# A change to a kernel

A Trainium2 kernel in raw Bass. Each change is traced through the code before it is run; then its result is given, and at the end why.

## The inputs

From the reference program:

~~~python
kernel_name = 'mk_audio_tower_d1_tok_aud1d768_r4_af593a'
~~~

The reference program's inputs, by name, type and shape:

~~~text
x: float32 [4, 120000]
L0_tok_cw0: float32 [128, 1, 10]
L0_tok_cb0: float32 [128]
L0_tok_gw0: float32 [128]
L0_tok_gb0: float32 [128]
L0_tok_cw1: float32 [128, 128, 3]
L0_tok_cb1: float32 [128]
L0_tok_gw1: float32 [128]
L0_tok_gb1: float32 [128]
L0_tok_cw2: float32 [128, 128, 3]
L0_tok_cb2: float32 [128]
L0_tok_gw2: float32 [128]
L0_tok_gb2: float32 [128]
L0_tok_cw3: float32 [128, 128, 3]
L0_tok_cb3: float32 [128]
L0_tok_gw3: float32 [128]
L0_tok_gb3: float32 [128]
L0_tok_cw4: float32 [128, 128, 3]
L0_tok_cb4: float32 [128]
L0_tok_gw4: float32 [128]
L0_tok_gb4: float32 [128]
L0_tok_cw5: float32 [128, 128, 2]
L0_tok_cb5: float32 [128]
L0_tok_gw5: float32 [128]
L0_tok_gb5: float32 [128]
L0_tok_pw: float32 [192, 128]
L0_tok_pb: float32 [192]
L0_attn_W_Q: float32 [12, 192, 64]
L0_attn_b_Q: float32 [12, 64]
L0_attn_W_K: float32 [12, 192, 64]
L0_attn_b_K: float32 [12, 64]
L0_attn_W_V: float32 [12, 192, 64]
L0_attn_b_V: float32 [12, 64]
L0_attn_W_O: float32 [12, 64, 192]
L0_attn_b_O: float32 [192]
L0_ffn_gate_w: float32 [192, 8]
L0_ffn_gate_b: float32 [8]
L0_ffn_w1: float32 [8, 192, 768]
L0_ffn_b1: float32 [8, 768]
L0_ffn_w2: float32 [8, 768, 192]
L0_ffn_b2: float32 [8, 192]
~~~

## The kernel

This version passes the check below. Parts that the changes do not touch are left out, as marked.

~~~python
from contextlib import ExitStack
import numpy as np
import concourse.bass as bass
from concourse import mybir
BATCH, SAMPLES = 4, 120000
COLS, PITCH = 125, 126
ROWS = [192, 96, 48, 24, 12, 6]
CONV_LAYERS, CH, GROUP = 6, 128, 4
TAPS0, STRIDE0 = 10, 5
PER_COL = SAMPLES // COLS
SUB, NBLK = 6, 32
WIN = STRIDE0 * (SUB - 1) + TAPS0
WSCALE = 64.0
BLK_STEP = SUB * STRIDE0
D, HEADS, DH, EXPERTS, FF = 192, 12, 64, 8, 768
D1 = D - 128
PAIRS = HEADS // 2
TOK = ROWS[5] * COLS
SEQ = TOK - 1
# ... lines 20 to 28 left out
SCALE = DH ** -0.5
MASKED = -1.0e5
ACT_ENGINE, DVE_ENGINE = "act", "dve"
# ... lines 32 to 35 left out
def tower_jobs():
    jobs = []
# ... lines 38 to 56 left out
    jobs += [("xtr", (0,), (DVE_ENGINE,)), ("xtr", (1,), (ACT_ENGINE,)), ("xtr", (2,), (DVE_ENGINE,))]
    jobs += [("q", (), (ACT_ENGINE,)), ("k", (), (ACT_ENGINE,)), ("v", (), (ACT_ENGINE,))]
    jobs += [("s", (k,), (ACT_ENGINE,)) for k in range(2)]
    return jobs
PROBS = 3
Z_AT = TT * 128
TILE_ORDER = (0, 4, 1, 5, 2, 3)
STEPS = 2 * TT
def pair_jobs(last):
    jobs = []
    for k in range(STEPS):
        ahead = k + 2
        if ahead < STEPS:
            jobs.append(("s", (ahead,), (ACT_ENGINE,)))
        elif ahead == STEPS + 1 and not last:
            jobs.append(("s", (STEPS,), (ACT_ENGINE,)))
        if k in (TT - 1, TT) and not last:
            jobs.append(("q" if k == TT - 1 else "k", (), (ACT_ENGINE,)))
        jobs.append(("pt", (k,), (DVE_ENGINE, ACT_ENGINE) if TILE_ORDER[k % TT] >= 4 else (DVE_ENGINE,)))
        if k:
            jobs.append(("z", (k - 1,), (ACT_ENGINE,)))
    if not last:
        jobs.append(("s", (STEPS + 1,), (ACT_ENGINE,)))
    jobs.append(("z", (STEPS - 1,), (ACT_ENGINE,)))
    if not last:
        jobs.append(("v", (), (ACT_ENGINE,)))
    jobs.append(("zt", (), (DVE_ENGINE,)))
    return jobs
def samples_jobs():
    return [("xt", (0,), (DVE_ENGINE,)), ("xt", (1,), (DVE_ENGINE,)), ("gram", (), (DVE_ENGINE,)),
            ("taps", (), (DVE_ENGINE,)), ("chan", (), (DVE_ENGINE,)), ("group", (0,), (DVE_ENGINE,))]
def post_jobs():
    jobs = [("wo", (0,), (DVE_ENGINE,)), ("wo", (1,), (DVE_ENGINE,))]
    xt0, xt1, gram, taps, chan, group = samples_jobs()
    jobs += [xt0, xt1, gram, ("tr", (0,), (DVE_ENGINE,)), ("tr", (1,), (ACT_ENGINE,)), taps,
# ... lines 92 to 99 stand in the diff
        POST: post_jobs()}
def ring_length(phase):
    return sum(job[0] != "z" for job in JOBS[phase])
while (ring_length(TOWER) + ring_length(LAST_PAIR) + ring_length(POST)) % 4:
    JOBS[POST].append(("pad", (), (DVE_ENGINE,)))
assert ring_length(SETUP) % 4 == 0 and ring_length(PAIR) % 4 == 0
PHASES = (SETUP, TOWER, PAIR, LAST_PAIR, POST)
def ring_positions(phase):
    positions, r, of_pt = [], 0, {}
    for kind, args, _ in JOBS[phase]:
        if kind == "z":
            positions.append(of_pt[args])
            continue
# ... lines 113 to 117 left out
RING = {f: ring_positions(f) for f in PHASES}
RING0 = {SETUP: 0, TOWER: 0, PAIR: ring_length(TOWER), LAST_PAIR: ring_length(TOWER),
# ... lines 120 to 122 left out
def readers(phase, engine):
    return sum(engine in job[2] for job in JOBS[phase])
# ... lines 125 to 127 left out
COUNTS = {
    "ps_full": tuple(len(JOBS[f]) for f in PHASES),
    "act_freed": tuple(readers(f, ACT_ENGINE) for f in PHASES),
    "dve_freed": tuple(readers(f, DVE_ENGINE) for f in PHASES),
    "x_loaded": (32, 32, 0, 0, 0),
    "var_ready": (1, CONV_LAYERS - 1 + LN_PARTS, 0, 0, 2),
    "rstd_ready": (1, CONV_LAYERS - 1 + LN_PARTS, 0, 0, 2),
# ... lines 135 to 167 left out
def at(sem, phase, k, b=None, pr=None):
    setup, *each = COUNTS[sem]
# ... lines 170 to 182 left out
    for n, (kind, args, who) in enumerate(JOBS[phase]):
        if ACT_ENGINE not in who:
# ... lines 185 to 202 left out
    before = sum(len(NORM_CHUNKS[i]) for i in range(1, layer))
    edge = 0
    for n, rows in enumerate(NORM_CHUNKS[layer]):
# ... lines 206 to 218 left out
def audio_tower(nc, ins, out):
# ... lines 220 to 223 left out
    with ctx:
        def sb(name, shape, dt=fp32):
            return ctx.enter_context(nc.sbuf_tensor(name, shape, dt))
        def sem(name):
            return ctx.enter_context(nc.semaphore(name))
        ident = sb("ident", [128, 128])
        ident_h = sb("ident_h", [128, 128], fp16)
        ident_b = sb("ident_b", [128, 128], bf16)
        causal_b = sb("causal_b", [128, 128], bf16)
        group_avg = sb("group_avg", [128, 128])
        cwt = [None] + [sb(f"cwt{l}", [CH, 2, 2 if l == 5 else 3, CH], fp16) for l in range(1, CONV_LAYERS)]
        cw0t = sb("cw0t", [3 * WIN, SUB, CH], fp16)
# ... lines 236 to 238 left out
        gram = sb("gram", [WIN, WIN + 1])
        tap_sums = sb("tap_sums", [TAPS0, TAPS0 + 1])
        quad = sb("quad", [CH, TAPS0])
        ones_col = sb("ones_col", [128, 1])
        wscale_col = sb("wscale_col", [128, 1])
        carry = sb("carry", [128, 2])
        pwt = sb("pwt", [CH, D])
        channel_par = sb("channel_par", [CH, 3, CONV_LAYERS])
# ... lines 247 to 252 left out
        bqkv = sb("bqkv", [128, 3, PAIRS])
# ... lines 254 to 259 left out
        before = sb("before", [128, 128])
# ... lines 261 to 294 left out
        xa = sb("xa", [PITCH, PER_COL + BLK_STEP + 2])
        xstack = sb("xstack", [PITCH, NBLK, 3 * WIN], fp16)
# ... lines 297 to 344 left out
        assert cursor[0] >= attention_end
# ... lines 346 to 360 left out
        assert cursor[0] <= heads_first
# ... lines 362 to 365 left out
        for _ in range(2):
# ... lines 367 to 373 left out
        assert cursor[0] <= ARENA - EXPERTS * (FF + PAIRS * D + D), cursor[0]
        ps = ctx.enter_context(nc.psum_tensor("ps", [128, 8 * 512], fp32))
        def slot(n):
            return ps[:, (n % 4) * 1024:(n % 4 + 1) * 1024]
        def bank(n, i):
            return ps[:, (n % 4) * 1024 + 512 * i:(n % 4) * 1024 + 512 * i + 512]
# ... lines 380 to 385 stand in the diff
        cw0_stacked = sem("cw0_stacked")
        q_bias_scaled = sem("q_bias_scaled")
        experts_loaded = sem("experts_loaded")
        moe_consts = sem("moe_consts")
        tiles_ready = sem("tiles_ready")
        xtile_loaded = [sem(f"xtile_loaded_{par}") for par in range(2)]
        rest_loaded = [sem(f"rest_loaded_{par}") for par in range(2)]
        scatter_begun = [sem(f"scatter_begun_{par}") for par in range(2)]
        out_scattered = [sem(f"out_scattered_{par}") for par in range(2)]
# ... lines 395 to 400 stand in the diff
        def wait(eng, name, phase, k, b=None, pr=None):
            assert at(name, phase, k, 0, 0) > 0, (name, phase, k)
            eng.wait_ge(S[name], at(name, phase, k, b, pr))
        def first_layer_rows(a, piece):
            j, i = piece // 3, piece % 3
            rows = a[:, 24 * j * PITCH:24 * (j + 1) * PITCH].rearrange("p (k m c) -> p m k c", m=SUB, c=PITCH)
            return rows[:, 2 * i:2 * i + 2, :, :]
        def split_views(layer, piece):
            if layer == 0:
                src = stage[:, piece % STAGES, :].rearrange("p (m k c) -> p m k c", m=2, c=PITCH)
                return src, first_layer_rows(hs[0][0], piece), first_layer_rows(hs[0][1], piece)
# ... lines 412 to 418 stand in the diff
                sp.dma_start(dst, src, allow_slow_non_contiguous=True).then_inc(loaded, 16)
                n_dmas[loaded] += 1
# ... lines 421 to 431 stand in the diff
            load(bo_b[:, :], ins["L0_attn_b_O"].partition_broadcast(128))
            load(gate_b[:, :], ins["L0_ffn_gate_b"].partition_broadcast(128))
# ... lines 434 to 443 stand in the diff
                    for buf, rows in ((wqkv0, (0, 128)), (wqkv1[0:D1], (128, D)), (wqkv1[D1:128], (128, D))):
                        if isinstance(pr, int):
                            src = w[pr, rows[0]:rows[1], :, :]
                        else:
                            src = w[bass.ds(pr, 1), rows[0]:rows[1], :, :].rearrange("a d h m -> (a d) h m")
                        sp.dma_start(buf[:, n, :].rearrange("p (h m) -> p h m", h=2), src
                                     ).then_inc(S["w_loaded"], 16)
            def stack_heads(phase, b, pr=None):
                for hh in range(2):
                    if hh == 1 and phase == PAIR:
                        wait(sp, "ps_full", phase, job_index(phase, "s", (STEPS - 1,)) + 1, b, pr)
                    rows = slice(DH * hh, DH * hh + DH)
                    halves = [slice(DH * part, DH * part + DH) for part in range(2)]
                    if hh == 0:
                        wait(sp, "q_split", phase, 1, b, pr)
                    for part in range(2):
                        sp.dma_start(q_stack[halves[part], hh, :], q_parts[rows, part, :]
                                     ).then_inc(S[f"head{hh}_stacked"], 16)
                    if hh == 0:
                        wait(sp, "parts_ready", phase, 1, b, pr)
                    for part in range(2):
                        sp.dma_start(k_stack[halves[part], hh, :, :], k_parts[rows, :, :]
                                     ).then_inc(S[f"head{hh}_stacked"], 16)
            load_pair(0)
            sp.wait_ge(pads_ready, 3)
# ... lines 469 to 484 left out
            def load_experts(some):
                for e in some:
                    sp.dma_start(w1b[0:D1, e, :], ins["L0_ffn_w1"][e, 128:D, :]).then_inc(experts_loaded, 16)
# ... lines 488 to 493 left out
            sp.dma_start(w1b[D1:D1 + 1, :, :], ins["L0_ffn_b1"].unsqueeze(0)).then_inc(experts_loaded, 16)
            sp.dma_start(b2[0:1, :, :], ins["L0_ffn_b2"].unsqueeze(0)).then_inc(experts_loaded, 16)
# ... lines 496 to 500 left out
            wait(sp, "ps_full", LAST_PAIR, len(JOBS[LAST_PAIR]), b)
            for e in range(EXPERTS):
                sp.dma_start(w1a[:, e, :], ins["L0_ffn_w1"][e, 0:128, :]).then_inc(experts_loaded, 16)
            wait(sp, "ends_ready", MOE, 0)
            for e in range(EXPERTS):
                end = sp.value_load(ends[0:1, e:e + 1], min_val=REGION * e, max_val=REGION * e + BATCH * SEQ)
                sp.dma_start(slot_dram[bass.ds(end, 128), :], empty_slot[:, :]).then_inc(slots_cleared, 16)
# ... lines 508 to 510 left out
            def load_x(i, par, first=False):
# ... lines 512 to 514 left out
                sp.dma_start(xtile[par], slot_dram[bass.ds(row_of(j), 128), 0:D]).then_inc(xtile_loaded[par], 16)
            def load_rest(i, par, first=False):
# ... lines 517 to 520 left out
                sp.dma_start(rest[par], slot_dram[bass.ds(row_of(j), 128), D:ROW]).then_inc(rest_loaded[par], 16)
# ... lines 522 to 541 left out
        @block.gpsimd
        def _(pool):
            steps = [0]
            def const(ins_, wait_last=True):
                steps[0] += 1
                ins_.then_inc(consts_ready, 1)
# ... lines 548 to 557 stand in the diff
            const(g.memset(group_avg[:, :], 1.0 / GROUP))
            const(g.affine_select(out=group_avg[:, :], in_=group_avg[:, :], compare_op=ALU.is_ge, fill=0.0,
                                  base=0, pattern=[[-GROUP, 128 // GROUP], [0, GROUP]], channel_multiplier=1))
            const(g.affine_select(out=group_avg[:, :], in_=group_avg[:, :], compare_op=ALU.is_ge, fill=0.0,
                                  base=GROUP - 1, pattern=[[GROUP, 128 // GROUP], [0, GROUP]],
                                  channel_multiplier=-1))
# ... lines 564 to 570 stand in the diff
            const(g.affine_select(out=before[:, :], in_=before[:, :], compare_op=ALU.is_gt, fill=0.0, base=0,
                                  pattern=[[1, 128]], channel_multiplier=-1))
            const(g.memset(segment[:, :, :], 1.0))
            const(g.memset(segment[:, :, 0:1], 0.0))
            for first in (region_first, taken):
                const(g.iota(first[:, :], pattern=[[REGION, EXPERTS]], base=0, channel_multiplier=0,
                             allow_small_or_imprecise_dtypes=True))
            const(g.iota(token_no[:, :], pattern=[[128, TT]], base=0, channel_multiplier=1,
                         allow_small_or_imprecise_dtypes=True))
            const(g.iota(edges[:, :], pattern=[[128, TILES]], base=0, channel_multiplier=0,
                         allow_small_or_imprecise_dtypes=True))
            const(g.iota(tile_ids[:, :], pattern=[[1, 32]], base=0, channel_multiplier=0,
                         allow_small_or_imprecise_dtypes=True))
# ... lines 584 to 595 stand in the diff
                    wait(pool, "ps_full", phase, job_index(phase, "v", ()) + 1, b, pr)
                times = wscale_col[:, :].unsqueeze(2).to_broadcast([128, 3, 128])
                g.tensor_tensor(w0_parts[:, 0, :, :], wqkv0[:, :, :], times, ALU.mult)
                g.tensor_tensor(w1_high[:, :, :], wqkv1[:, :, :], times, ALU.mult)
                g.tensor_tensor(wqkv0[:, :, :], wqkv0[:, :, :], times, ALU.mult)
                g.tensor_tensor(wqkv1[:, :, :], wqkv1[:, :, :], times, ALU.mult).then_inc(S["w_step"], 1)
# ... lines 602 to 605 left out
            def group_rstd(phase, k, b=None):
                wait(pool, "var_ready", phase, k, b)
                g.tensor_tensor(tmp[:, 2:3], tmp[:, 1:2], neg_half[:, 0:1], ALU.pow).then_inc(S["rstd_ready"], 1)
            def split_next(b, pr):
                wait(pool, "head1_stacked", PAIR, 0, b, pr)
                once = ones_col[:, :].to_broadcast([128, TOK])
                for kind, full, parts in (("q", q_full, q_parts), ("k", k_full, k_parts)):
                    wait(pool, "act_freed", PAIR, freed(PAIR, ACT_ENGINE, job_index(PAIR, kind, ())), b, pr)
                    g.tensor_tensor(parts[:, 0, :], full, once, ALU.mult).then_inc(S[f"{kind}_high"], 1)
# ... lines 615 to 626 stand in the diff
                load_samples((b + 1) & (BATCH - 1))
                for n in range(1, CONV_LAYERS):
                    group_rstd(TOWER, n, b)
                for p in range(LN_PARTS):
                    two = slice(2 * p, 2 * p + 2)
                    wait(pool, "var_ready", TOWER, CONV_LAYERS + p, b)
# ... lines 633 to 640 left out
                group_rstd(POST, 2, b)
                wait(pool, "slots_ready", POST, 1, b)
                g.tensor_tensor(carry[:, 0:1], ones_col[:, :], ones_col[:, :], ALU.mult
                                ).then_inc(S["scatters_begun"], 1)
                for t in range(TT):
                    rows = SEQ - 128 * (TT - 1) if t == TT - 1 else 128
                    pool.indirect_dma_start(out=slot_dram,
                                            out_offset=bass.IndirectOffsetOnAxis(ap=slots[0:rows, t:t + 1], axis=0),
                                            in_=token_rows[0:rows, t, :], in_offset=None
                                            ).then_inc(S["scattered"], 16)
                wait(pool, "scattered", POST, 16 * TT, b)
                g.tensor_tensor(carry[:, 1:2], ones_col[:, :], ones_col[:, :], ALU.mult).then_inc(S["rows_free"], 1)
            wait(pool, "ps_full", MOE, 0)
            wait(pool, "rows_free", MOE, 0)
            steps[0] = 0
            def moe_const(ins_):
                steps[0] += 1
                ins_.then_inc(moe_consts, 1)
                pool.wait_ge(moe_consts, steps[0])
# ... lines 660 to 678 left out
        def _(act):
            a = nc.scalar
            def jobs_of(phase):
                for n in ACT_ORDER[phase]:
                    kind, args, who = JOBS[phase][n]
                    yield slot_of(phase, n), n, kind, args
            for g, n, kind, args in jobs_of(SETUP):
                wait(act, "ps_full", SETUP, n + 1)
                if kind == "cw0t":
                    src = bank(g, 0).bitcast(fp16)[0:3 * WIN, 0:SUB * CH].rearrange("p (m c) -> p m c", m=SUB)
                    a.activation(cw0f[:, :], bank(g, 1)[0:TAPS0, 0:CH], ACT.Copy)
                    a.activation(cw0t[:, :, :], src, ACT.Copy).then_inc(S["act_freed"], 1)
                elif kind == "pwt":
                    a.activation(pwt[:, :], bank(g, 0)[:, 0:D], ACT.Copy).then_inc(S["act_freed"], 1)
# ... lines 693 to 710 left out
            def attention_job(phase, g, n, kind, args, b, pr=None):
# ... lines 712 to 751 left out
                else:
                    assert kind == "z"
                    (k,) = args
                    i, hh = TILE_ORDER[k % TT], k // TT
# ... lines 756 to 759 left out
            act.wait_ge(params_loaded, 16 * n_dmas[params_loaded])
            act.wait_ge(q_bias_scaled, 1)
            with act.Fori(0, BATCH) as b:
                layer = 0
                for g, n, kind, args in jobs_of(TOWER):
                    if kind == "conv":
# ... lines 766 to 769 left out
                        rows = cut[0]
# ... lines 771 to 829 left out
        def _(dve):
            v = nc.vector
            state = {"phase": SETUP, "n": 0, "b": None, "pr": None}
# ... lines 833 to 836 left out
                ins_.then_inc(S["dve_step"], 1)
                dve.wait_ge(S["dve_step"], at("dve_step", state["phase"], state["n"], state["b"], state["pr"]))
            def carry_wait():
                v.memset(spare[:, 3:4], 0.0)
            def leave():
                index = PHASES.index(state["phase"])
# ... lines 843 to 849 stand in the diff
            v.memset(logits[:, :, :], 0.0).then_inc(pads_ready, 1)
            v.memset(lnmv[:, :, :], 0.0).then_inc(pads_ready, 1)
            v.memset(w1_low[D1:128, :, :], 0.0).then_inc(pads_ready, 1)
            dve.wait_ge(pads_ready, 7)
            dve.wait_ge(weights_loaded, 16 * n_dmas[weights_loaded])
            step(v.tensor_scalar(cw0s[:, :], cw0n[:, :], WSCALE, None, ALU.mult))
            for m in range(SUB):
                o = STRIDE0 * m
                last = v.tensor_copy(cw0pad[:, m, o:o + TAPS0], cw0s[:, :])
            step(last)
            for m in range(SUB):
                o = STRIDE0 * m
                v.tensor_copy(cw0pad[:, m, WIN + o:WIN + o + TAPS0], cw0pad[:, m, o:o + TAPS0])
# ... lines 863 to 873 stand in the diff
                v.scalar_tensor_tensor(out=cwt[l][:, 1, :, :], in0=src, scalar=WSCALE, in1=cwt[l][:, 0, :, :],
                                       op0=ALU.mult, op1=ALU.subtract).then_inc(S["dve_freed"], 1)
            def group_stats(layer, pieces, b):
                step(last_bn[0])
                carry_wait()
                step(v.bn_aggr(mv[:, :], bn[:, 0:pieces, :].rearrange("p n s -> p (n s)")))
                step(v.tensor_tensor(ms[:, 0:1], mv[:, 0:1], channel_par[:, 0, layer:layer + 1], ALU.add))
                v.scalar_tensor_tensor(out=ms[:, 1:2], in0=ms[:, 0:1], scalar=ms[:, 0:1], in1=mv[:, 1:2],
                                       op0=ALU.mult, op1=ALU.add).then_inc(S["channel_stats"], 1)
            def group_affine(phase, layer, g, n, b=None):
# ... lines 884 to 886 left out
                dve.wait_ge(S["dve_freed"], at("dve_freed", phase, freed(phase, DVE_ENGINE, n), b))
                step(v.scalar_tensor_tensor(out=tmp[:, 0:1], in0=gm[:, 0:1], scalar=gm[:, 0:1], in1=gm[:, 1:2],
                                            op0=ALU.mult, op1=ALU.subtract))
                v.tensor_scalar(tmp[:, 1:2], tmp[:, 0:1], -1.0, EPS, ALU.mult, ALU.add
                                ).then_inc(S["var_ready"], 1)
                step(v.tensor_tensor(tmp[:, 3:4], channel_par[:, 0, layer:layer + 1], gm[:, 0:1], ALU.subtract))
                wait(dve, "rstd_ready", phase, {SETUP: 1, TOWER: layer, POST: 2}[phase], b)
                scale = affine[:, 0:1] if layer else tmp[:, 0:1]
                step(v.tensor_tensor(scale, tmp[:, 2:3], channel_par[:, 1, layer:layer + 1], ALU.mult))
                if layer == 0:
                    v.tensor_scalar(affine[:, 0:1], scale, 1.0 / WSCALE, None, ALU.mult)
                v.scalar_tensor_tensor(out=affine[:, 1:2], in0=tmp[:, 3:4], scalar=scale,
                                       in1=channel_par[:, 2, layer:layer + 1], op0=ALU.mult, op1=ALU.add
# ... lines 900 to 931 left out
            def scaled_part(p, b):
                two = slice(2 * p, 2 * p + 2)
                wait(dve, "rstd_ready", TOWER, CONV_LAYERS + p, b)
                v.scalar_tensor_tensor(out=lnb[:, two], in0=lnmv[:, two, 0], scalar=-1.0, in1=lnr[:, two],
                                       op0=ALU.mult, op1=ALU.mult).then_inc(S["ln_scaled"], 1)
# ... lines 937 to 973 left out
            def attention_job(phase, n, kind, args, b, pr=None):
                g = slot_of(phase, n)
                wait(dve, "ps_full", phase, n + 1, b, pr)
                if kind in ("q", "k"):
                    wait(dve, "act_freed", phase, freed(phase, ACT_ENGINE, n), b, pr)
# ... lines 979 to 1003 left out
            def split_samples(phase, b=None):
                wait(dve, "x_loaded", phase, 32 if phase == SETUP else 0, b)
                main = xa[:, 0:PER_COL].rearrange("p (n k) -> p n k", k=BLK_STEP)
                tail = xa[:, BLK_STEP:BLK_STEP + PER_COL].rearrange("p (n k) -> p n k", k=BLK_STEP)[:, :, 0:WIN - BLK_STEP]
                v.tensor_copy(xstack[:, :, 0:BLK_STEP], main)
                step(v.tensor_copy(xstack[:, :, BLK_STEP:WIN], tail))
                v.tensor_tensor(xstack[:, :, WIN:WIN + BLK_STEP], main, xstack[:, :, 0:BLK_STEP], ALU.subtract)
                v.tensor_tensor(xstack[:, :, WIN + BLK_STEP:2 * WIN], tail, xstack[:, :, BLK_STEP:WIN], ALU.subtract)
                v.tensor_copy(xstack[:, :, 2 * WIN:3 * WIN], xstack[:, :, 0:WIN]).then_inc(S["x_split"], 1)
            def samples_job(phase, n, b=None):
                kind, args, _ = JOBS[phase][n]
# ... lines 1015 to 1022 left out
                elif kind in ("gram", "taps"):
                    wait(dve, "ps_full", phase, n + 1, b)
                    dst, m = (gram, WIN) if kind == "gram" else (tap_sums, TAPS0)
                    v.tensor_copy(dst[:, 0:m], bank(g, 0)[0:m, 0:m])
                    v.tensor_copy(dst[:, m:m + 1], bank(g, 1)[0:m, 0:1]).then_inc(S["dve_freed"], 1)
                elif kind == "chan":
                    wait(dve, "ps_full", phase, n + 1, b)
                    count = float(COLS * ROWS[0] - 1)
                    bias = channel_par[:, 0, 0:1]
                    v.tensor_scalar(ms[:, 0:1], bank(g, 0)[:, TAPS0:TAPS0 + 1], 1.0 / count, bias, ALU.mult,
                                    ALU.add)
                    v.tensor_tensor(quad[:, :], bank(g, 0)[:, 0:TAPS0], cw0n[:, :], ALU.mult
                                    ).then_inc(S["dve_freed"], 1)
                    dve.wait_ge(S["dve_freed"], at("dve_freed", phase, freed(phase, DVE_ENGINE, n), b))
                    step(v.reduce_sum(mv[:, 0:1], quad[:, :], AX.X))
                    step(v.scalar_tensor_tensor(out=tmp[:, 0:1], in0=ms[:, 0:1], scalar=2.0, in1=bias,
                                                op0=ALU.mult, op1=ALU.subtract))
                    step(v.tensor_tensor(tmp[:, 1:2], tmp[:, 0:1], bias, ALU.mult))
                    v.scalar_tensor_tensor(out=ms[:, 1:2], in0=mv[:, 0:1], scalar=1.0 / count,
                                           in1=tmp[:, 1:2], op0=ALU.mult, op1=ALU.add
                                           ).then_inc(S["channel_stats"], 1)
# ... lines 1044 to 1058 stand in the diff
                    if kind == "conv0":
                        if (24 * args[0], args[1]) == (FIRST_OVER_ROWS, 0):
                            wait(dve, "rows_free", TOWER, 0, b)
                        wait(dve, "act_freed", TOWER, freed(TOWER, ACT_ENGINE, n), b)
                        split((0, 3 * args[0] + args[1]), b)
                    elif kind == "group":
# ... lines 1065 to 1068 left out
                        if 1 <= layer <= 4:
                            r = 0
                            for c, rows in enumerate(NORM_CHUNKS[layer]):
                                wait(dve, "norm_done", TOWER, norm_chunk_of(layer, r), b)
                                split((layer, c), b)
                                r += rows
# ... lines 1075 to 1077 left out
                    elif kind == "conv":
# ... lines 1079 to 1082 left out
                        wait(dve, "act_freed", TOWER, freed(TOWER, ACT_ENGINE, n), b)
                        rows = ys[layer].rearrange("p (r c) -> p r c", c=PITCH)
                        for c in cut:
                            if r + c == ROWS[layer]:
                                v.bn_stats(bn[:, pieces, :], rows[:, r:r + c - 1, 0:COLS])
                                last_bn[0] = v.bn_stats(bn[:, pieces + 1, :], rows[:, r + c - 1, 0:COLS - 1])
                                pieces += 2
                            else:
                                last_bn[0] = v.bn_stats(bn[:, pieces, :], rows[:, r:r + c, 0:COLS])
                                pieces += 1
                            r += c
                    elif kind == "embed":
# ... lines 1095 to 1105 left out
                        dve.wait_ge(S["dve_freed"], at("dve_freed", TOWER, freed(TOWER, DVE_ENGINE, n), b))
# ... lines 1107 to 1139 left out
                for n, (kind, args, who) in enumerate(JOBS[POST]):
# ... lines 1141 to 1147 left out
                    if kind == "wo":
                        take_token_rows(g, args[0], lambda i, k, m: h[0:m, i, :] if k == 1 else h[:, i:i + 2, :])
                        dve.wait_ge(S["dve_freed"], at("dve_freed", POST, freed(POST, DVE_ENGINE, n), b))
# ... lines 1151 to 1159 left out
                    elif kind == "gate":
# ... lines 1161 to 1165 left out
                        dve.wait_ge(S["dve_freed"], at("dve_freed", POST, freed(POST, DVE_ENGINE, n), b))
# ... lines 1167 to 1177 left out
                    elif kind == "rank":
# ... lines 1179 to 1182 left out
                        dve.wait_ge(S["dve_freed"], at("dve_freed", POST, freed(POST, DVE_ENGINE, n), b))
# ... lines 1184 to 1255 left out
        def _(pe):
            t = nc.tensor
            def slot_free(phase, n, b=None, pr=None):
                if phase in (PAIR, LAST_PAIR):
# ... lines 1260 to 1262 left out
                    jobs = [m for m, position in enumerate(RING[of]) if position == r]
# ... lines 1264 to 1284 left out
            def samples_job(phase, n, b=None):
                kind, args, _ = JOBS[phase][n]
# ... lines 1287 to 1290 left out
                if kind == "xt":
                    if args[0] == 0:
                        wait(pe, "x_split", phase, 2 if phase == SETUP else 1, b)
                    half = NBLK // 2
                    for i in range(half):
                        dst = bank(g, i // 8).bitcast(fp16)[0:3 * WIN, (i % 8) * PITCH:(i % 8 + 1) * PITCH]
                        last = t.transpose(dst, xstack[:, half * args[0] + i, :], ident_h[0:PITCH, 0:PITCH])
                elif kind == "gram":
                    for k in range(NBLK - 1):
                        x = xa[0:COLS, BLK_STEP * k:BLK_STEP * k + WIN]
                        flags = dict(start=k == 0, stop=k == NBLK - 2)
                        t.matmul(bank(g, 0)[0:WIN, 0:WIN], x, x, **flags)
                        last = t.matmul(bank(g, 1)[0:WIN, 0:1], x, ones_col[0:COLS, :], **flags)
                elif kind == "taps":
                    wait(pe, "dve_freed", phase, freed(phase, DVE_ENGINE, before(n)), b)
                    carry_wait(g)
                    for m in range(SUB):
                        o = STRIDE0 * m
                        flags = dict(start=m == 0, stop=False)
                        pick_ = ident[0:WIN, o:o + TAPS0]
                        t.matmul(bank(g, 0)[0:TAPS0, 0:TAPS0], pick_, gram[:, o:o + TAPS0], **flags)
                        t.matmul(bank(g, 1)[0:TAPS0, 0:1], pick_, gram[:, WIN:WIN + 1], **flags)
                    for m in range(SUB):
                        o = BLK_STEP * (NBLK - 1) + STRIDE0 * m
                        cols = COLS - 1 if m == SUB - 1 else COLS
                        flags = dict(start=False, stop=m == SUB - 1)
                        x = xa[0:cols, o:o + TAPS0]
                        t.matmul(bank(g, 0)[0:TAPS0, 0:TAPS0], x, x, **flags)
                        last = t.matmul(bank(g, 1)[0:TAPS0, 0:1], x, ones_col[0:cols, :], **flags)
                elif kind == "chan":
                    wait(pe, "dve_freed", phase, freed(phase, DVE_ENGINE, before(n)), b)
                    last = t.matmul(bank(g, 0)[:, 0:TAPS0 + 1], cw0f[:, :], tap_sums[:, :], start=True, stop=True)
                else:
                    assert kind == "group"
# ... lines 1325 to 1335 stand in the diff
                    continue
                if kind == "cwt":
                    (l,) = args
                    taps = 2 if l == 5 else 3
                    w = cwn[l].rearrange("p (i k) -> p k i", k=taps)
                    for k in range(taps):
                        last = t.transpose(bank(n, 0)[:, k * CH:(k + 1) * CH], w[:, k, :], ident[:, :])
                elif kind == "cw0t":
                    pe.wait_ge(cw0_stacked, 1)
                    dst = bank(n, 0).bitcast(fp16)
                    t.transpose(bank(n, 1)[0:TAPS0, 0:CH], cw0n[:, :], ident[:, :])
                    for m in range(SUB):
                        last = t.transpose(dst[0:3 * WIN, m * CH:(m + 1) * CH], cw0pad[:, m, :], ident_h[:, :])
                elif kind == "pwt":
                    t.transpose(bank(n, 0)[:, 0:128], pwn[:, 0, :], ident[:, :])
                    last = t.transpose(bank(n, 0)[:, 128:D], pwn[0:D1, 1, :], ident[0:D1, 0:D1])
                else:
                    last = t.transpose(bank(n, 0)[:, 0:128], ident[:, :], ident[:, :])
                last.then_inc(S["ps_full"], 1)
            def token_transposes(g, part):
                for i in range(TT):
                    m = tile_rows(i)
                    if part == 0:
                        last = t.transpose(slot(g)[:, 128 * i:128 * i + m], xn[0:m, i, 0:128], ident[0:m, 0:m])
                    else:
                        last = t.transpose(slot(g)[0:D1, 128 * i:128 * i + m], xn[0:m, i, 128:D], ident[0:m, 0:m])
# ... lines 1362 to 1367 left out
            def attention_job(phase, n, kind, args, b, pr=None):
# ... lines 1369 to 1371 left out
                if kind in ("q", "k"):
                    if kind == "q":
                        wait(pe, "w_split", phase, 0, b, pr)
                    if kind == "q" and phase == TOWER:
                        keep_busy(g, 3)
                        wait(pe, "dve_freed", TOWER, freed(TOWER, DVE_ENGINE, n - 1), b)
                        wait(pe, "act_freed", TOWER, freed(TOWER, ACT_ENGINE, n - 1), b)
# ... lines 1379 to 1392 left out
                elif kind == "s":
                    (k,) = args
                    i, hh = TILE_ORDER[k % TT], k % STEPS // TT
# ... lines 1396 to 1409 left out
                    for lo in range(0, end, 512):
                        hi = min(lo + 512, end)
                        diagonal = lo <= 128 * i < hi
                        for a, (q, keys) in enumerate(terms):
                            last = t.matmul(slot(g)[0:m, lo:hi], q, keys[:, lo:hi], start=a == 0,
                                            stop=a == len(terms) - 1 and not diagonal)
                        if diagonal:
                            last = t.matmul(slot(g)[0:m, 128 * i:end], ident_b[0:m, 0:m], causal_b[0:m, 0:m],
                                            start=False, stop=True)
                elif kind == "pt":
# ... lines 1420 to 1423 left out
                    for c in range(i + 1):
                        kk = tile_rows(c)
                        last = t.transpose(slot(g)[0:kk, 128 * c:128 * c + m],
                                           prob[k % PROBS][0:m, 128 * c:128 * c + kk], ident[0:m, 0:m])
                elif kind == "z":
                    (k,) = args
                    i, hh = TILE_ORDER[k % TT], k // TT
# ... lines 1431 to 1434 left out
                    wait(pe, "dve_freed", phase, freed(phase, DVE_ENGINE, done), b, pr)
                    if i >= 4:
                        wait(pe, "act_freed", phase, freed(phase, ACT_ENGINE, done), b, pr)
                    for c in range(i + 1):
                        kk = tile_rows(c)
                        last = t.matmul(slot(g)[0:m, Z_AT:Z_AT + DH], probt[k % 2][0:kk, c, 0:m],
                                        vt[0:kk, c, DH * hh:DH * hh + DH], start=c == 0, stop=c == i)
                else:
                    assert kind == "zt"
                    done = job_index(phase, "z", (STEPS - 1,))
                    wait(pe, "act_freed", phase, freed(phase, ACT_ENGINE, done), b, pr)
                    for i in range(TT):
# ... lines 1447 to 1453 stand in the diff
                    if kind in ("q", "k", "v", "s"):
                        attention_job(TOWER, n, kind, args, b)
                        continue
                    slot_free(TOWER, n, b)
                    if kind == "conv0":
                        j, i = args
                        for k in range(2):
                            last = t.matmul(bank(g, k)[:, 0:4 * PITCH], cw0t[:, 2 * i + k, :],
                                            xt[:, 4 * j:4 * j + 4, :].rearrange("p k c -> p (k c)"),
                                            start=True, stop=True)
                    elif kind == "group":
# ... lines 1465 to 1467 left out
                    elif kind == "conv":
# ... lines 1469 to 1471 left out
                        taps = 2 if layer == 5 else 3
                        parts = [a.rearrange("p (r c) -> p r c", c=PITCH) for a in hs[layer - 1]]
                        terms = [(tap, w, 0) for tap in range(taps) for w in (0, 1)]
                        terms += [(tap, 0, 1) for tap in range(taps)]
                        for k, c in enumerate(cut):
                            need = 2 * (r + c) - 2 + taps - 1
# ... lines 1478 to 1482 left out
                            for tap, w, x in terms:
# ... lines 1484 to 1486 left out
                                last = t.matmul(bank(g, k)[:, 0:c * PITCH].rearrange("p (r c) -> p r c", c=PITCH),
                                                cwt[layer][:, w, tap, :], parts[x][:, f:f + 2 * c - 1:2, :],
                                                start=(tap, w, x) == terms[0], stop=(tap, w, x) == terms[-1])
                            r += c
                    elif kind == "embed":
# ... lines 1492 to 1495 left out
                        for q, i in enumerate((2 * args[0], 2 * args[0] + 1)):
                            m = tile_rows(i)
                            last = t.matmul(bank(g, 0)[0:m, q * D:(q + 1) * D],
                                            h5t[:, 128 * i:128 * i + m], pwt[:, :], start=True, stop=True)
                    else:
                        assert kind == "xtr"
# ... lines 1502 to 1506 left out
                        for i in range(TT):
                            m = tile_rows(i)
                            last = t.transpose(bank(g, 0).bitcast(fp16)[:, 128 * i:128 * i + m],
                                               xn_operand[args[0]][0:m, i, :], ident_h[0:m, 0:m])
                    last.then_inc(S["ps_full"], 1)
                with pe.Fori(0, PAIRS - 1) as pr:
                    for n, (kind, args, who) in enumerate(JOBS[PAIR]):
                        attention_job(PAIR, n, kind, args, b, pr)
                for n, (kind, args, who) in enumerate(JOBS[LAST_PAIR]):
                    attention_job(LAST_PAIR, n, kind, args, b)
                for n, (kind, args, who) in enumerate(JOBS[POST]):
                    g = slot_of(POST, n)
                    if (kind, args) != ("tr", (1,)):
                        slot_free(POST, n, b)
                    if (kind, args) == ("tr", (0,)):
                        slot_free(POST, n + 1, b)
                    if kind in ("xt", "gram", "taps", "chan", "group"):
# ... lines 1524 to 1529 stand in the diff
                            for a in range(PAIRS):
                                last = t.matmul(bank(g, q // 2)[0:m, (q % 2) * D:(q % 2 + 1) * D],
                                                zt[:, a, 128 * i:128 * i + m], wo[:, a, :], start=a == 0,
                                                stop=a == PAIRS - 1)
                    elif kind == "tr":
# ... lines 1535 to 1537 left out
                    elif kind == "gate":
                        wait(pe, "dve_freed", POST, freed(POST, DVE_ENGINE, job_index(POST, "tr", (0,))), b)
                        wait(pe, "act_freed", POST, freed(POST, ACT_ENGINE, job_index(POST, "tr", (1,))), b)
# ... lines 1541 to 1550 left out
                    else:
                        last = t.transpose(bank(g, 0)[:, 0:128], ident[:, :], ident[:, :])
# ... lines 1553 to 1557 left out
            def make_xt(i, par):
                pe.wait_ge(xtile_loaded[par], i * 16 + 16)
                t.transpose(bank(0, par)[:, 0:128], xtile[par][:, 0:128], ident[:, :])
                t.transpose(bank(0, par)[0:D1, 128:256], xtile[par][:, 128:D], ident[:, :]).then_inc(xt_full, 1)
# ... lines 1562 to 1626 left out
    arrays, args = {}, {}
# ... lines 1628 to 1630 left out
        args[name] = nc.dram_tensor(f"in_{name}", a.shape, mybir.dt.from_np(a.dtype), kind="ExternalInput").ap()
# ... lines 1632 to 1635 left out
~~~

## The check

Each version is built for the chip and then run in the instruction-level simulator with its race detector on. The run must end, and the outputs must be finite and agree with the reference within bounds. A version can fail by a data race, a semaphore race, a deadlock, NaN or inf, wrong values, a read of memory that it has not written, or a refusal by the build. The simulator fills memory that was never written with NaN and refuses most reads of bytes that still belong to an earlier tile.

## Change 1, to the kernel above

~~~diff
--- before.py
+++ after.py
@@ -92,8 +92,10 @@
              chan, ("gate", (), (DVE_ENGINE,)), group, ("rank", (), (DVE_ENGINE,))]
     return jobs
 def setup_jobs():
-    jobs = [("cwt", (l,), (DVE_ENGINE,)) for l in range(1, CONV_LAYERS)]
-    jobs += [("cw0t", (), (ACT_ENGINE,)), ("pwt", (), (ACT_ENGINE,))] + samples_jobs()
+    xt0, xt1, gram, taps, chan, group = samples_jobs()
+    cwt = [None] + [("cwt", (l,), (DVE_ENGINE,)) for l in range(1, CONV_LAYERS)]
+    jobs = [cwt[1], cwt[2], cwt[3], ("cw0t", (), (ACT_ENGINE,)), gram, xt0, taps, chan, xt1, group,
+            ("pwt", (), (ACT_ENGINE,)), cwt[4], cwt[5]]
     return jobs + [("pad", (), (ACT_ENGINE,))] * (-len(jobs) % 4)
 SETUP, TOWER, PAIR, LAST_PAIR, POST, MOE = range(6)
 JOBS = {SETUP: setup_jobs(), TOWER: tower_jobs(), PAIR: pair_jobs(False), LAST_PAIR: pair_jobs(True),
@@ -380,6 +382,7 @@
         S = {name: sem(name) for name in COUNTS}
         consts_ready = sem("consts_ready")
         weights_loaded = sem("weights_loaded")
+        first_loaded = sem("first_loaded")
         params_loaded = sem("params_loaded")
         slots_cleared = sem("slots_cleared")
         pads_ready = sem("pads_ready")
@@ -395,6 +398,7 @@
         xt_full, hid_full, hidt_full, y_full = sem("xt_full"), sem("hid_full"), sem("hidt_full"), sem("y_full")
         xt_taken, hid_taken, y_taken = sem("xt_taken"), sem("hid_taken"), sem("y_taken")
         hidt_taken_dve, hidt_taken_act = sem("hidt_taken_dve"), sem("hidt_taken_act")
+        WARM_CONSTS, FIRST_CONSTS = 2, 5
         N_CONSTS = 26
         N_MOE_CONSTS = 2
         block = ctx.enter_context(nc.Block())
@@ -412,7 +416,7 @@
             r = sum(NORM_CHUNKS[layer][:piece])
             cut = slice(r * PITCH, (r + NORM_CHUNKS[layer][piece]) * PITCH)
             return ys[layer][:, cut], hs[layer][0][:, cut], hs[layer][1][:, cut]
-        n_dmas = {weights_loaded: 0, params_loaded: 0}
+        n_dmas = {weights_loaded: 0, first_loaded: 0, params_loaded: 0}
         @block.sync
         def _(sp):
             def load(dst, src, loaded=params_loaded):
@@ -421,11 +425,17 @@
             def col(a):
                 return a.rearrange("(p a) -> p a", a=1)
             load(cw0n[:, :], ins["L0_tok_cw0"].rearrange("o i k -> o (i k)"), weights_loaded)
+            for n, name in enumerate(("cb", "gw", "gb")):
+                load(channel_par[:, n, 0:1], col(ins[f"L0_tok_{name}0"]), first_loaded)
             for l in range(1, CONV_LAYERS):
                 load(cwn[l], ins[f"L0_tok_cw{l}"].rearrange("o i k -> o (i k)"), weights_loaded)
             load(pwn[:, 0, :], ins["L0_tok_pw"][0:128, :], weights_loaded)
             load(pwn[0:D1, 1, :], ins["L0_tok_pw"][128:D, :], weights_loaded)
-            for l in range(CONV_LAYERS):
+            for n, name in enumerate("QKV"):
+                for hh in range(2):
+                    load(bqkv[DH * hh:DH * hh + DH, n, :],
+                         ins[f"L0_attn_b_{name}"].rearrange("(a h) m -> h m a", h=2)[hh, :, :], first_loaded)
+            for l in range(1, CONV_LAYERS):
                 for n, name in enumerate(("cb", "gw", "gb")):
                     load(channel_par[:, n, l:l + 1], col(ins[f"L0_tok_{name}{l}"]))
             load(pb_b[:, :], ins["L0_tok_pb"].partition_broadcast(128))
@@ -434,10 +444,6 @@
             load(gw0[:, :], ins["L0_ffn_gate_w"][0:128, :])
             load(gw1[:, :], ins["L0_ffn_gate_w"][128:D, :])
             load(wo[:, :, :], ins["L0_attn_W_O"].rearrange("(a h) m d -> (h m) a d", h=2))
-            for n, name in enumerate("QKV"):
-                for hh in range(2):
-                    load(bqkv[DH * hh:DH * hh + DH, n, :],
-                         ins[f"L0_attn_b_{name}"].rearrange("(a h) m -> h m a", h=2)[hh, :, :])
             def load_pair(pr):
                 for n, name in enumerate("QKV"):
                     w = ins[f"L0_attn_W_{name}"].rearrange("(a h) d m -> a d h m", h=2)
@@ -548,10 +554,28 @@
                 if wait_last:
                     pool.wait_ge(consts_ready, steps[0])
             g = nc.gpsimd
-            for m in (ident, ident_h, ident_b):
+            def identity(m):
                 const(g.memset(m[:, :], 0.0))
                 const(g.affine_select(out=m[:, :], in_=m[:, :], compare_op=ALU.not_equal, fill=1.0, base=0,
                                       pattern=[[-1, 128]], channel_multiplier=1))
+            def load_samples(b):
+                x = ins["x"][b:b + 1, :] if isinstance(b, int) else ins["x"][bass.ds(b, 1), :]
+                rows = x.rearrange("a (p n) -> (a p) n", n=PER_COL)
+                pool.dma_start(xa[0:COLS, 0:PER_COL], rows).then_inc(S["x_loaded"], 16)
+                pool.dma_start(xa[0:COLS - 1, PER_COL:PER_COL + STRIDE0], rows[1:COLS, 0:STRIDE0]
+                               ).then_inc(S["x_loaded"], 16)
+            identity(ident_h)
+            assert steps[0] == WARM_CONSTS
+            g.tensor_tensor(carry[:, 1:2], ident_h[:, 0:1], ident_h[:, 0:1], ALU.mult).then_inc(S["rows_free"], 1)
+            pool.wait_ge(S["rows_free"], 1)
+            pool.wait_ge(S["x_split"], 1)
+            load_samples(0)
+            identity(ident)
+            const(g.memset(ones_col[:, :], 1.0))
+            assert steps[0] == FIRST_CONSTS
+            g.memset(xstack[:, :, :], 0.0).then_inc(pads_ready, 1)
+            pool.wait_ge(pads_ready, 1)
+            identity(ident_b)
             const(g.memset(causal_b[:, :], 0.0))
             const(g.affine_select(out=causal_b[:, :], in_=causal_b[:, :], compare_op=ALU.is_ge, fill=MASKED,
                                   base=0, pattern=[[-1, 128]], channel_multiplier=1))
@@ -564,7 +588,6 @@
             const(g.iota(prefer[:, :], pattern=[[-1, EXPERTS]], base=EXPERTS, channel_multiplier=0,
                          allow_small_or_imprecise_dtypes=True))
             const(g.memset(neg_half[:, :], -0.5))
-            const(g.memset(ones_col[:, :], 1.0))
             const(g.memset(wscale_col[:, :], WSCALE))
             const(g.memset(ones[:, :], 1.0))
             const(g.memset(before[:, :], 1.0))
@@ -584,12 +607,6 @@
             const(g.iota(tile_firsts[:, :], pattern=[[128, 32]], base=0, channel_multiplier=0,
                          allow_small_or_imprecise_dtypes=True))
             assert steps[0] == N_CONSTS
-            def load_samples(b):
-                x = ins["x"][b:b + 1, :] if isinstance(b, int) else ins["x"][bass.ds(b, 1), :]
-                rows = x.rearrange("a (p n) -> (a p) n", n=PER_COL)
-                pool.dma_start(xa[0:COLS, 0:PER_COL], rows).then_inc(S["x_loaded"], 16)
-                pool.dma_start(xa[0:COLS - 1, PER_COL:PER_COL + STRIDE0], rows[1:COLS, 0:STRIDE0]
-                               ).then_inc(S["x_loaded"], 16)
             def split_weights(phase, b=None, pr=None):
                 wait(pool, "w_loaded", phase, 144 if phase == SETUP else 0, b, pr)
                 if phase != SETUP:
@@ -615,12 +632,8 @@
                     wait(pool, f"{kind}_high", PAIR, 1, b, pr)
                     last = g.tensor_tensor(parts[:, 1, :], full, parts[:, 0, :], ALU.subtract)
                     last.then_inc(S["q_split" if kind == "q" else "parts_ready"], 1)
-            g.tensor_tensor(carry[:, 1:2], ones_col[:, :], ones_col[:, :], ALU.mult).then_inc(S["rows_free"], 1)
-            pool.wait_ge(S["rows_free"], 1)
-            pool.wait_ge(S["x_split"], 1)
-            load_samples(0)
+            group_rstd(SETUP, 1)
             split_weights(SETUP)
-            group_rstd(SETUP, 1)
             with pool.Fori(0, BATCH) as b:
                 wait(pool, "x_split", TOWER, 0, b)
                 wait(pool, "ps_full", TOWER, 0, b)
@@ -843,7 +856,6 @@
                 assert state["n"] == COUNTS["dve_step"][index], (index, state["n"])
             v.memset(xa[:, :], 0.0).then_inc(S["x_split"], 1)
             v.memset(cw0pad, 0.0).then_inc(pads_ready, 1)
-            v.memset(xstack[:, :, :], 0.0).then_inc(pads_ready, 1)
             v.memset(empty_slot[:, 0:2 * D], 0.0)
             v.memset(empty_slot[:, 2 * D:ROW].bitcast(i32), NO_TOKEN).then_inc(pads_ready, 1)
             v.memset(onehot[:, :, :], 0.0).then_inc(pads_ready, 1)
@@ -863,11 +875,8 @@
                 last = v.tensor_tensor(cw0pad[:, m, 2 * WIN + o:2 * WIN + o + TAPS0], cw0s[:, :],
                                        cw0pad[:, m, o:o + TAPS0], ALU.subtract)
             last.then_inc(cw0_stacked, 1)
-            for n, (kind, args, who) in enumerate(JOBS[SETUP]):
-                if kind != "cwt":
-                    continue
+            def scale_weights(n, l):
                 wait(dve, "ps_full", SETUP, n + 1)
-                (l,) = args
                 taps = 2 if l == 5 else 3
                 src = bank(n, 0)[:, 0:taps * CH].rearrange("p (k c) -> p k c", k=taps)
                 step(v.tensor_scalar(cwt[l][:, 0, :, :], src, WSCALE, None, ALU.mult))
@@ -1044,15 +1053,20 @@
                 else:
                     assert (kind, args) == ("group", (0,))
                     group_affine(phase, 0, g, n, b)
-            split_samples(SETUP)
-            dve.wait_ge(params_loaded, 16 * n_dmas[params_loaded])
-            v.tensor_scalar(bqkv[:, 0, :], bqkv[:, 0, :], SCALE, None, ALU.mult).then_inc(q_bias_scaled, 1)
             for n, (kind, args, who) in enumerate(JOBS[SETUP]):
+                if kind == "cwt":
+                    scale_weights(n, args[0])
+                if (kind, args) == ("cwt", (1,)):
+                    split_samples(SETUP)
+                if kind == "taps":
+                    dve.wait_ge(first_loaded, 16 * n_dmas[first_loaded])
+                    v.tensor_scalar(bqkv[:, 0, :], bqkv[:, 0, :], SCALE, None, ALU.mult).then_inc(q_bias_scaled, 1)
                 if kind in ("xt", "gram", "taps", "chan", "group"):
                     samples_job(SETUP, n)
             leave()
             with dve.Fori(0, BATCH) as b:
                 enter(TOWER, b)
+                dve.wait_ge(params_loaded, 16 * n_dmas[params_loaded])
                 pieces = 0
                 for n, (kind, args, who) in enumerate(JOBS[TOWER]):
                     g = n
@@ -1325,11 +1339,18 @@
                     wait(pe, "channel_stats", phase, 1, b)
                     last = t.matmul(bank(g, 0)[:, 0:2], group_avg[:, :], ms[:, :], start=True, stop=True)
                 last.then_inc(S["ps_full"], 1)
-            pe.wait_ge(consts_ready, N_CONSTS)
+            pe.wait_ge(consts_ready, WARM_CONSTS)
+            for _ in range(48):
+                t.matmul(bank(3, 1)[:, 0:128], ident_h[:, :], ident_h[:, :], start=True, stop=True)
+            pe.wait_ge(consts_ready, FIRST_CONSTS)
             pe.wait_ge(weights_loaded, 16 * n_dmas[weights_loaded])
             for n, (kind, args, who) in enumerate(JOBS[SETUP]):
                 slot_free(SETUP, n)
                 if kind in ("xt", "gram", "taps", "chan", "group"):
+                    if kind == "gram":
+                        wait(pe, "x_loaded", SETUP, 32)
+                    if kind == "group":
+                        pe.wait_ge(consts_ready, N_CONSTS)
                     if kind == "chan":
                         wait(pe, "act_freed", SETUP, freed(SETUP, ACT_ENGINE, job_index(SETUP, "cw0t", ())))
                     samples_job(SETUP, n)
@@ -1447,7 +1468,6 @@
                         m = tile_rows(i)
                         last = t.transpose(slot(g)[:, 128 * i:128 * i + m], z[0:m, i, :], ident[0:m, 0:m])
                 last.then_inc(S["ps_full"], 1)
-            pe.wait_ge(params_loaded, 16 * n_dmas[params_loaded])
             with pe.Fori(0, BATCH) as b:
                 for n, (kind, args, who) in enumerate(JOBS[TOWER]):
                     g = n
@@ -1524,6 +1544,7 @@
                         samples_job(POST, n, b)
                         continue
                     if kind == "wo":
+                        pe.wait_ge(params_loaded, 16 * n_dmas[params_loaded])
                         tiles = range(4) if args[0] == 0 else range(4, TT)
                         for q, i in enumerate(tiles):
                             m = tile_rows(i)
~~~

### Trace

1. Hunks, in order.
 - `setup_jobs`: reorders the thirteen SETUP jobs; touches ring slots and `ps_full`, `act_freed` and `dve_freed` numbering.
 - New semaphore `first_loaded`; constants `WARM_CONSTS` = 2 and `FIRST_CONSTS` = 5; new `n_dmas` entry.
 - SP: column 0 of `channel_par` and all of `bqkv` now count on `first_loaded`; the old bqkv block goes.
 - Pool: `ident_h` first, then the `rows_free` start, the sample load, `ident`, `ones_col`, a memset of `xstack` with an increment of `pads_ready`, then `ident_b`. The old `ones_col`, `load_samples` and startup block go. `group_rstd(SETUP, 1)` moves ahead of `split_weights(SETUP)`.
 - DVE: the `xstack` memset goes; cwt scaling becomes a function called in job order; `split_samples` runs after cwt 1; the q-bias scaling runs before taps; the `params_loaded` wait moves into the batch loop.
 - PE: 48 warm matmuls into `bank(3, 1)`; split constant waits; an `x_loaded` wait at gram; the `params_loaded` wait moves to "wo".

2. SETUP ring. Jobs are cwt1, cwt2, cwt3, cw0t, gram, xt0, taps, chan, xt1, group, pwt, cwt4, cwt5: 13, plus 3 pads = 16, as 5+2+6 = 13 was before. The assertion `ring_length(SETUP) % 4 == 0` holds. `scale_weights` reads `bank(n, 0)` with the same n that PE uses. DVE walks JOBS in order, so `dve_freed` increments follow the new numbering. Closed.

3. Warm matmuls. `bank(3, 1)` is slot 3, columns 512 to 1023 of it. Its next user is job 3, cw0t: `t.transpose(bank(n, 1)[0:TAPS0, 0:CH], ...)`, also on PE. The Trainium skill states that matmuls start and complete in program order. ACT reads that bank only after `ps_full` 4. Operand `ident_h` is covered by `consts_ready` 2, Pool's first two increments, and Pool waits after each. Closed.

4. First reads by PE. After 5 constants `ident_h`, `ident` and `ones_col` exist; cwt and gram need no other constant. Group reads `group_avg`, behind `pe.wait_ge(consts_ready, N_CONSTS)`. The number stays 26, because `ones_col` and the identities only moved. `ident_b` and `causal_b` are read later still. Closed.

5. Does gram read `xa` too early? `wait(pe, "x_loaded", SETUP, 32)` covers both sample DMAs; Pool issues them after `pool.wait_ge(S["x_split"], 1)`, the DVE memset of `xa`. The xt jobs keep their `x_split` 2 wait. Taps waits on `dve_freed` of `before(n)`, whose body is left out; if that gives xt0, the preceding sample job, its release follows gram's on DVE. Closed as far as printed.

6. Parameters. `first_loaded` gets 3 + 6 = 9 DMAs, and DVE waits for 144 before taps; chan reads `channel_par[:, 0, 0:1]` after that. ACT reads `bqkv` behind `q_bias_scaled`, which follows the whole `first_loaded` wait. DVE reads columns 1 to 5 after its `params_loaded` wait in the loop. PE's `wo` and later `gw0`, `gw1` are behind the moved wait; `pwt` comes from ACT. Closed.

7. Could the order deadlock? DVE waits for `pads_ready` 7, which now needs Pool's memset. Pool reaches that after `x_split` 1, which DVE gives by its first memset. PE's cw0t needs `cw0_stacked`, given by DVE after the pad and `weights_loaded` waits. DVE then needs cwt1 on PE, which precedes cw0t. Pool's `group_rstd(SETUP, 1)` waits on group, whose inputs need no `w_split`. SP's loads need nothing from Pool before `load_pair(0)`. No cycle appears.

8. Pool's new operands. `g.tensor_tensor(carry[:, 1:2], ident_h[:, 0:1], ...)` reads SBUF that `const` has waited for and writes `carry`, allocated by its own `sb` call. The 126-partition `xstack` memset is SBUF too. Legal.

9. `pads_ready`, before. DVE incremented it for `cw0pad`, `xstack`, `empty_slot`, `onehot`, `logits`, `lnmv`, `w1_low`: seven, all from one engine, whose queue the Trainium skill calls strict FIFO. SP's `sp.wait_ge(pads_ready, 3)` was thus met by one definite set: the first three.

10. `pads_ready`, after. DVE gives six: `cw0pad`, `empty_slot`, `onehot`, `logits`, `lnmv`, `w1_low`. Pool gives one: `g.memset(xstack[:, :, :], 0.0).then_inc(pads_ready, 1)`. DVE's wait for 7 needs all, so `xstack` is safe for `split_samples`. Does Pool's `pool.wait_ge(pads_ready, 1)` have one meaning? DVE's `cw0pad` memset is issued right after the `xa` memset, with no wait on Pool. Value 1 can come from `cw0pad` or from `xstack`; nothing orders the two. Pool's wait can therefore pass with its own memset unfinished.

11. Does SP's unchanged wait for 3 still have one meaning? The value 3 can be `cw0pad`, `empty_slot`, `onehot`, or `xstack`, `cw0pad`, `empty_slot`. Both sets contain `empty_slot`, so the fill that SP stores later is present either way and the data come out right. The identity of the increments still depends on the relative pace of Pool and DVE: Pool first finishes two constants and issues two DMAs, while DVE runs its memsets freely. No printed wait puts Pool's increment before or after DVE's second or third.

12. Does either ambiguity also make a data race? After Pool's wait the next instruction writes `ident_b`, not `xstack`. The readers and writers of `xstack` on DVE are behind 7. So no bytes are exposed; what remains is a fault of the semaphore itself.

13. Weighing. The order of jobs, loads and constants closes, and so do values and progress. The one definite defect is `pads_ready`, raised by two unordered engines while two partial waits, Pool's for 1 and SP's for 3, can be met by different increments. It exists on every schedule, and the check counts such a wait as a failure even when the data are right. Forecast: a semaphore race on `pads_ready`, first at Pool's wait for 1 or SP's wait for 3.

Verdict before the run: it fails with a semaphore race (chance of passing: 14 in 100).

### Result

The version failed with a semaphore race.

~~~text
SemaphoreRace: Pool (I-813) waits for semaphore $139 pads_ready >= 1, which can be met by DVE (I-1881) (incremented it to 1) and also by Pool (I-811) (incremented it to 7): on hardware the wait may pass after either.
~~~

## Trying a fix

Steps 10 and 11 found this fault. In the message, DVE's increment to 1 is the `cw0pad` memset and Pool's to 7 is its `xstack` memset; Pool's wait for 1 accepts either. The repair tried here orders Pool's increment after DVE's six, which also settles SP's wait for 3.

~~~diff
--- before.py
+++ after.py
@@ -574,6 +574,7 @@
             const(g.memset(ones_col[:, :], 1.0))
             assert steps[0] == FIRST_CONSTS
+            pool.wait_ge(pads_ready, 6)
             g.memset(xstack[:, :, :], 0.0).then_inc(pads_ready, 1)
-            pool.wait_ge(pads_ready, 1)
+            pool.wait_ge(pads_ready, 7)
             identity(ident_b)
             const(g.memset(causal_b[:, :], 0.0))
~~~

Value 6 can come only from DVE's six memsets, so SP's 3 is met by DVE alone and Pool's increment is always the seventh. The total stays 7, as DVE's wait and any left-out one expect. DVE issues all six before it waits for 7, and none of them waits on Pool, so no cycle arises. The remaining risk is a second fault in the reordered setup, hidden by this early stop and resting partly on left-out lines. Chance of passing: 80 in 100.

The patched version passed the check.

The run confirms that fixing Pool's increment as the seventh clears the race; it was not run on a chip. The patch cures the fault but adds more order than needed: Pool's `xstack` memset and the constants behind it now wait for all six DVE memsets, giving up that overlap. A semaphore of its own for the Pool memset, with a wait before `split_samples` and DVE's wait for `pads_ready` lowered from 7 to 6, would keep it; that version was not run. "any left-out one" guesses at waits not shown.

## Why change 1 failed

The message reports a wait that may pass after either of two increments. For a wait for at least a count, an increment that the wait did not count races only when it is ordered neither after the wait nor after the increments that the wait counted. Pool's increment stands before Pool's wait, and nothing orders it after DVE's first. Before the change one engine's in-order queue gave all the increments of `pads_ready`, so each partial wait had one meaning. A chip would likely not be harmed through the reported wait: the next Pool instruction writes `ident_b`, and DVE waits for the full total before it touches `xstack`.

The trace in hindsight. The forecast was right, by the right cause. Step 10 decided it. Step 11 is incomplete in "Pool first finishes two constants": `assert steps[0] == FIRST_CONSTS` just before the memset shows five. Its two sets for SP's wait for 3 stand; the message does not reach that wait. In the patched version DVE's first three increments always meet it. Step 5 rested on the left-out body of `before(n)`, and the safety of SP's data was argued in step 11 without the lines after `sp.wait_ge(pads_ready, 3)`. The passing run, with job order, constant counts and parameter waits unchanged, supports steps 2 to 8 in the simulator only; step 7's argument needs one more link, Pool's wait for DVE's six memsets, which wait for nothing on Pool.

To carry over. When a memset moves to another engine but keeps its increment on a shared semaphore, list every engine that raises that semaphore and check each wait below the full total, the mover's own wait included.
